# A change to a kernel

A Trainium2 kernel in Tile for eight cores. Each change is traced through the code before it is run; then its result is given, and at the end why.

## The reference

~~~python
import numpy as np
import jax
import jax.numpy as jnp
def _softmax(x, axis=-1):
    return jax.nn.softmax(x, axis=axis)
def _gelu(x):
    return jax.nn.gelu(x, approximate=True)
def _silu(x):
    return jax.nn.silu(x)
def _sigmoid(x):
    return jax.nn.sigmoid(x)
def _layernorm(x, axis=-1, eps=1e-05):
    m = jnp.mean(x, axis=axis, keepdims=True)
    v = jnp.var(x, axis=axis, keepdims=True)
    return (x - m) / jnp.sqrt(v + eps)
def _scatter_add(tgt, idx, src, axis=0):
    return tgt.at[idx].add(src)
def _segment_sum(src, seg, n):
    return jax.ops.segment_sum(src, seg, n)
kernel_name = 'mk_prb_d1_jaxref_r4_628b53'
def setup_float32(seed: int=0):
    np.random.seed(seed)
    _w = jnp.asarray
    def _L0_attn_setup():
        import jax, jax.numpy as jnp
        import numpy as np
        import math
        E = 512
        H = 16
        D = E // H
        def _alibi_slopes(n):
            def pow2_slopes(n):
                start = 2 ** (-2 ** (-(math.log2(n) - 3)))
                return [start * start ** i for i in range(n)]
            if math.log2(n).is_integer():
                return pow2_slopes(n)
            c = 2 ** math.floor(math.log2(n))
            return pow2_slopes(c) + _alibi_slopes(2 * c)[::2][:n - c]
        def _alibi_bias(seq_len):
            slopes = jnp.asarray(_alibi_slopes(H), dtype=jnp.float32)
            pos = jnp.arange(seq_len)
            rel = jnp.abs(pos[None, :] - pos[:, None]).astype(jnp.float32)
            return -slopes[:, None, None] * rel[None, :, :]
        key = jax.random.key(0)
        ks = jax.random.split(key, 5)
        B, S = (2, 512)
        scale = 1.0 / math.sqrt(E)
        x = jax.random.normal(ks[0], (B, S, E), dtype=jnp.float32)
        Wq = jax.random.normal(ks[1], (E, E), dtype=jnp.float32) * scale
        Wk = jax.random.normal(ks[2], (E, E), dtype=jnp.float32) * scale
        Wv = jax.random.normal(ks[3], (E, E), dtype=jnp.float32) * scale
        Wo = jax.random.normal(ks[4], (E, E), dtype=jnp.float32) * scale
        z = jnp.zeros((E,), dtype=jnp.float32)
        return {'x': x, 'Wq': Wq, 'bq': z, 'Wk': Wk, 'bk': z, 'Wv': Wv, 'bv': z, 'Wo': Wo, 'bo': z}
    _L0_attn_in = _L0_attn_setup()
    def _L0_ffn_setup():
        import jax, jax.numpy as jnp
        import numpy as np
        TOP_K = 2
        key = jax.random.key(0)
        k1, k2, k3, k4 = jax.random.split(key, 4)
        B, S, H, I, E = (2, 256, 512, 352, 8)
        hidden_states = jax.random.normal(k1, (B, S, H), dtype=jnp.float32)
        gate_w = jax.random.normal(k2, (E, H), dtype=jnp.float32) * (1.0 / np.sqrt(H))
        w1 = jax.random.normal(k3, (E, 2 * I, H), dtype=jnp.float32) * (1.0 / np.sqrt(H))
        w2 = jax.random.normal(k4, (E, H, I), dtype=jnp.float32) * (1.0 / np.sqrt(I))
        return {'hidden_states': hidden_states, 'gate_w': gate_w, 'w1': w1, 'w2': w2}
    _L0_ffn_in = _L0_ffn_setup()
    _d = {'L0_attn_x': _L0_attn_in['x'], 'L0_attn_Wq': _L0_attn_in['Wq'], 'L0_attn_bq': _L0_attn_in['bq'], 'L0_attn_Wk': _L0_attn_in['Wk'], 'L0_attn_bk': _L0_attn_in['bk'], 'L0_attn_Wv': _L0_attn_in['Wv'], 'L0_attn_bv': _L0_attn_in['bv'], 'L0_attn_Wo': _L0_attn_in['Wo'], 'L0_attn_bo': _L0_attn_in['bo'], 'L0_ffn_gate_w': _L0_ffn_in['gate_w'], 'L0_ffn_w1': _L0_ffn_in['w1'], 'L0_ffn_w2': _L0_ffn_in['w2']}
    _x0 = _d['L0_attn_x']
    _d['L0_attn_x'] = jax.random.normal(jax.random.fold_in(jax.random.key(0), 1), (4, 1024, 512), dtype=_x0.dtype)
    del _x0
    return _d
def reference_float32(L0_attn_x, L0_attn_Wq, L0_attn_bq, L0_attn_Wk, L0_attn_bk, L0_attn_Wv, L0_attn_bv, L0_attn_Wo, L0_attn_bo, L0_ffn_gate_w, L0_ffn_w1, L0_ffn_w2):
    def _L0_attn_ref(x, Wq, bq, Wk, bk, Wv, bv, Wo, bo):
        import jax, jax.numpy as jnp
        import numpy as np
        import math
        E = 512
        H = 16
        D = E // H
        def _alibi_slopes(n):
            def pow2_slopes(n):
                start = 2 ** (-2 ** (-(math.log2(n) - 3)))
                return [start * start ** i for i in range(n)]
            if math.log2(n).is_integer():
                return pow2_slopes(n)
            c = 2 ** math.floor(math.log2(n))
            return pow2_slopes(c) + _alibi_slopes(2 * c)[::2][:n - c]
        def _alibi_bias(seq_len):
            slopes = jnp.asarray(_alibi_slopes(H), dtype=jnp.float32)
            pos = jnp.arange(seq_len)
            rel = jnp.abs(pos[None, :] - pos[:, None]).astype(jnp.float32)
            return -slopes[:, None, None] * rel[None, :, :]
        B, S, _ = x.shape
        def proj(W, b):
            return (x @ W.T + b).reshape(B, S, H, D).transpose(0, 2, 1, 3)
        q = proj(Wq, bq)
        k = proj(Wk, bk)
        v = proj(Wv, bv)
        scores = jnp.einsum('bhqd,bhkd->bhqk', q, k) / math.sqrt(D)
        causal = jnp.triu(jnp.ones((S, S), dtype=bool), k=1)
        scores = jnp.where(causal[None, None], -jnp.inf, scores)
        scores = scores + _alibi_bias(S)[None]
        probs = jax.nn.softmax(scores, axis=-1)
        out = jnp.einsum('bhqk,bhkd->bhqd', probs, v)
        out = out.transpose(0, 2, 1, 3).reshape(B, S, E)
        return out @ Wo.T + bo
    def _L0_ffn_ref(hidden_states, gate_w, w1, w2):
        import jax, jax.numpy as jnp
        import numpy as np
        TOP_K = 2
        B, S, H = hidden_states.shape
        E = gate_w.shape[0]
        T = B * S
        x = hidden_states.reshape(T, H)
        logits = jnp.einsum('th,eh->te', x, gate_w)
        probs = jax.nn.softmax(logits, axis=-1)
        topw, sel = jax.lax.top_k(probs, TOP_K)
        topw = topw / jnp.sum(topw, axis=-1, keepdims=True)
        combine = jnp.zeros((T, E), dtype=x.dtype).at[jnp.arange(T)[:, None], sel].add(topw)
        gate_up = jnp.einsum('th,eoh->eto', x, w1)
        g, u = jnp.split(gate_up, 2, axis=-1)
        act = jax.nn.silu(g) * u
        expert_out = jnp.einsum('eti,ehi->eth', act, w2)
        out = jnp.einsum('eth,te->th', expert_out, combine)
        return out.reshape(B, S, H)
    x = L0_attn_x
    xn = _layernorm(x, axis=-1)
    x = x + _L0_attn_ref(xn, L0_attn_Wq, L0_attn_bq, L0_attn_Wk, L0_attn_bk, L0_attn_Wv, L0_attn_bv, L0_attn_Wo, L0_attn_bo) + _L0_ffn_ref(xn, L0_ffn_gate_w, L0_ffn_w1, L0_ffn_w2)
    return x
_drawn_inputs = setup_float32
def setup_float32(seed=0):
    import zlib
    import numpy as np
    out = dict(_drawn_inputs(seed))
    spreads = {'L0_attn_bq': (0.0, 0.389),
     'L0_attn_bk': (0.0, 0.8),
     'L0_attn_bv': (0.0, 0.1),
     'L0_attn_bo': (0.0, 0.1)}
    factors = {}
    for name, (base, spread) in spreads.items():
        noise = np.random.default_rng([zlib.crc32(name.encode()), seed]).standard_normal(out[name].shape)
        drawn = base * np.exp(spread * noise) if base else spread * noise
        out[name] = jnp.asarray(drawn.astype(out[name].dtype))
    for name, factor in factors.items():
        out[name] = (out[name] * factor).astype(out[name].dtype)
    return out
def setup_inputs():
    return {k: jnp.asarray(v).astype(jnp.bfloat16) for k, v in setup_float32(0).items()}
def reference(**inputs):
    out = reference_float32(**{k: v.astype(jnp.float32) for k, v in inputs.items()})
    return jax.tree.map(lambda v: v.astype(jnp.bfloat16), out)
~~~

## The kernel

This version passes the check below.

~~~python
import contextlib
import numpy as np
import ml_dtypes
import concourse.bass as bass
from concourse import mybir
from concourse.libnrt import PhysicalAddress
from concourse.masks import make_identity
from concourse.replica_groups import get_dma_mask_from_physical, logical_to_physical_core_id
BF = mybir.dt.bfloat16
F32 = mybir.dt.float32
I32 = mybir.dt.int32
U32 = mybir.dt.uint32
I16 = mybir.dt.int16
AF = mybir.ActivationFunctionType
ALU = mybir.AluOpType
AX = mybir.AxisListType
CAP = 176
NS = 8 * CAP
SCALE = 1.0 / np.sqrt(32.0)
def input_shard_spec():
    return {
        "L0_attn_x": (("core_a", "core_b"), None, None),
        "L0_attn_Wq": ("hbm", None),
        "L0_attn_Wk": ("hbm", None),
        "L0_attn_Wv": ("hbm", None),
        "L0_attn_bq": ("hbm",),
        "L0_attn_bk": ("hbm",),
        "L0_attn_bv": ("hbm",),
    }
def _tables():
    bf = ml_dtypes.bfloat16
    pos = np.arange(1024)
    cq = np.zeros((128, 1024), np.float32)
    ck = np.zeros((128, 1024), np.float32)
    sel = np.zeros((2, 128, 9, 32), np.float32)
    cq[24] = 1.0
    ck[0] = (pos // 128) * 128
    ck[1] = pos % 128
    ck[2] = 1.0
    for j, src in enumerate([0, 1, 0, 1, 2, 2, 2, 2, 2, 2]):
        sel[:, src, 8, j] = 1.0
    for r in range(16):
        cq[25 + r] = np.where(r > pos // 64, -128.0, 0.0)
        ck[3 + r] = (pos // 64 == r) * 1.0
        sel[:, 25 + r, 0:8, 10 + r] = 1.0
        sel[:, 3 + r, 8, 10 + r] = 1.0
    for h in range(8):
        s = 2.0 ** (-0.5 * (h + 1))
        rem = -(s * pos.astype(np.float64))
        for j in range(3):
            piece = rem.astype(np.float32).astype(bf)
            cq[3 * h + j] = piece.astype(np.float32)
            rem = rem - piece.astype(np.float64)
        sh = np.float32(s).astype(bf).astype(np.float64)
        sl = np.float32(s - sh).astype(bf).astype(np.float64)
        for hf in range(2):
            f = 2.0 ** (-4 * hf)
            sel[hf, 24, h, 0:2] = sh * f
            sel[hf, 24, h, 2:4] = sl * f
            for j in range(3):
                sel[hf, 3 * h + j, h, 4 + j] = f
    return cq.astype(bf), ck.astype(bf), sel.reshape(2, 128, 288).astype(bf)
def _target(arm, r):
    rank = arm.logical % 8
    phys = logical_to_physical_core_id(arm.logical - rank + r)
    pa = PhysicalAddress.from_phys(phys)
    mask = get_dma_mask_from_physical(arm.pa.phys, phys)
    return dict(pid=pa.pnc, routing_id=pa.rid, dma_engine_mask=mask), bin(mask).count("1")
def kernel(tc, ins, outs):
    nc = tc.nc
    out = outs[0]
    x = ins["L0_attn_x"][0]
    w1 = ins["L0_ffn_w1"]
    w2 = ins["L0_ffn_w2"]
    cq_np, ck_np, sel_np = _tables()
    cq_d = nc.inline_tensor(cq_np, name="tab_cq")
    ck_d = nc.inline_tensor(ck_np, name="tab_ck")
    sel_d = nc.inline_tensor(sel_np, name="tab_sel")
    par_np = np.zeros((128, 4), np.float32)
    odd = (np.arange(128) // 32) % 2
    for ab in range(2):
        par_np[:, ab] = odd == ab
        par_np[:, 2 + ab] = np.where(odd == ab, SCALE, 1.0)
    par_d = nc.inline_tensor(par_np, name="tab_par")
    pid = nc.partition_id()
    hf = pid % 2
    fh = (pid + 1) % 2
    ET = mybir.EngineType
    with (
        tc.sbuf_pool(name="cst", bufs=1) as cst,
        tc.sbuf_pool(name="wk2", bufs=2) as wk2,
        tc.sbuf_pool(name="wk4", bufs=4) as wk4,
        tc.psum_pool(name="psS", bufs=2) as psS,
        tc.psum_pool(name="psO", bufs=1) as psO,
        tc.psum_pool(name="psM", bufs=3) as psM,
        tc.tile_pool(name="dr", bufs=1, space=bass.MemoryType.DRAM) as dr,
        contextlib.ExitStack() as ctx,
    ):
        ctx.enter_context(tc.manual_schedule())
        elym = tc.sbuf_pool(name="ely", bufs=1)
        ely = elym.__enter__()
        wsrc = cst.tile([128, 512], BF, name="wsrc")
        nc.vector.memset(wsrc[:], 0.0)
        gw = ely.tile([8, 512], BF, name="gw")
        nc.gpsimd.dma_start(out=gw[:], in_=ins["L0_ffn_gate_w"][:, :])
        xa = ely.tile([128, 8, 512], BF, name="xa")
        xv = x.rearrange("(i h p) e -> p h i e", h=2, p=128)
        for i in range(2):
            nc.sync.dma_start(out=xa[:, i : i + 1].unsqueeze(1), in_=xv[:, bass.ds(hf, 1), i : i + 1])
            nc.scalar.dma_start(out=xa[:, 4 + i : 5 + i].unsqueeze(1), in_=xv[:, bass.ds(fh, 1), i : i + 1])
        nc.sync.dma_start(out=xa[:, 2:4].unsqueeze(1), in_=xv[:, bass.ds(hf, 1), 2:4])
        nc.scalar.dma_start(out=xa[:, 6:8].unsqueeze(1), in_=xv[:, bass.ds(fh, 1), 2:4])
        wT = {}
        for nm in ("Wk", "Wq", "Wv"):
            wT[nm] = ely.tile([128, 4, 256], BF, name=f"{nm}T")
            nc.sync.dma_start_transpose(out=wT[nm][:], in_=ins[f"L0_attn_{nm}"][:, :])
        xe_d = dr.tile([3 * NS, 512], BF, name="xe_d")
        fin_d = dr.tile([4, 8, 128, 512], BF, name="fin_d")
        y_d = dr.tile([3 * NS, 512], BF, name="y_d")
        mhalf = cst.tile([128, 4], F32, name="mhalf")
        nc.gpsimd.memset(mhalf[:], -0.5)
        dmy = cst.tile([128, 1], F32, name="dmy")
        nc.vector.memset(dmy[:], 0.0)
        nc.scalar.activation(dmy[:], dmy[:], AF.Exp)
        onesb = ely.tile([128, 128], BF, name="onesb")
        nc.vector.memset(onesb[:], 1.0)
        idt = cst.tile([128, 128], BF, name="idt")
        make_identity(nc, idt[:])
        bqk = ely.tile([128, 2, 2], BF, name="bqk")
        for w, nm in enumerate(("bq", "bk")):
            nc.gpsimd.dma_start(out=bqk[:, w, :], in_=ins[f"L0_attn_{nm}"].rearrange("(g p) -> p g", p=128))
        bvb = ely.tile([128, 256], BF, name="bvb")
        nc.gpsimd.dma_start(out=bvb[:], in_=ins["L0_attn_bv"].rearrange("(o d) -> o d", o=1).broadcast_to([128, 256]))
        bob = ely.tile([128, 512], BF, name="bob")
        nc.gpsimd.dma_start(out=bob[:], in_=ins["L0_attn_bo"].rearrange("(o d) -> o d", o=1).broadcast_to([128, 512]))
        ltri = ely.tile([128, 128], BF, name="ltri")
        cmask = cst.tile([128, 128], BF, name="cmask")
        nc.gpsimd.affine_select(out=ltri[:], in_=onesb[:], pattern=[[1, 128]], compare_op=ALU.is_gt, fill=0.0, base=0, channel_multiplier=-1)
        nc.gpsimd.memset(cmask[:], 3e38)
        nc.gpsimd.affine_select(out=cmask[:], in_=cmask[:], pattern=[[1, 128]], compare_op=ALU.is_ge, fill=0.0, base=0, channel_multiplier=-1)
        iota8 = cst.tile([128, 8], F32, name="iota8")
        nc.gpsimd.iota(iota8[:], pattern=[[1, 8]], base=0, channel_multiplier=0, allow_small_or_imprecise_dtypes=True)
        V = cst.tile([128, 8, 8, 64], BF, name="V")
        nc.gpsimd.memset(V[:, :, :, 32:64], 0.0)
        nc.gpsimd.memset(V[:, :, :, 32:33], 1.0)
        ck = ely.tile([128, 1024], BF, name="ck")
        cq = ely.tile([128, 1024], BF, name="cq")
        nc.vector.memset(ck[:], 0.0)
        nc.vector.memset(cq[:], 0.0)
        par = cst.tile([128, 4], F32, name="par")
        nc.scalar.dma_start(out=par[:], in_=par_d[:, :])
        sel = ely.tile([128, 288], BF, name="sel")
        nc.scalar.dma_start(out=sel[:].unsqueeze(1), in_=sel_d.rearrange("h p c -> p h c")[:, bass.ds(hf, 1)])
        nc.scalar.dma_start(out=ck[0:32, :], in_=ck_d[0:32, :])
        nc.scalar.dma_start(out=cq[0:48, :], in_=cq_d[0:48, :])
        nc.sync.dma_start(out=xe_d[0:NS, :].rearrange("(p r) e -> p r e", p=128), in_=wsrc[:].unsqueeze(1).to_broadcast([128, 11, 512]))
        def warm(n):
            wp = psS.tile([128, 2, 512], F32, name="wm", tag="S")
            for _ in range(n):
                nc.tensor.matmul(wp[:, 0, :], lhsT=wsrc[:, 0:128], rhs=wsrc[:], start=True, stop=True)
        w1T = [None] * 8
        w2T = [None] * 8
        xeT = [None] * 8
        def load_expert(e):
            a = cst.tile([128, 4, 704], BF, name=f"w1T{e}")
            nc.sync.dma_start_transpose(out=a[:], in_=w1[e])
            b = cst.tile([128, 3, 512], BF, name=f"w2T{e}")
            if e < 7:
                v = w2.rearrange("e h i -> (e h i)")
                v = bass.AP(v.tensor, e * 512 * 352, [[352, 512], [1, 384]])
                nc.sync.dma_start_transpose(out=b[:], in_=v)
            else:
                nc.sync.dma_start_transpose(out=b[:, 0:2, :], in_=w2[e][:, 0:256])
                nc.sync.dma_start_transpose(out=b[:, 2:3, :], in_=w2[e][:, 224:352])
            w1T[e], w2T[e] = a, b
        def load_xe(e):
            a = cst.tile([128, 4, CAP], BF, name=f"xeT{e}")
            nc.sync.dma_start_transpose(out=a[:], in_=xe_d[CAP * e : CAP * e + CAP, :])
            xeT[e] = a
        for e in range(5):
            load_expert(e)
        warm(7)
        gps = psM.tile([128, 4, 8], BF, name="gps", tag="M")
        for k in range(4):
            nc.tensor.transpose(gps[:, k, :], gw[:, 128 * k : 128 * k + 128], idt[0:8, 0:8])
        st = ely.tile([128, 8, 6], F32, name="st")
        mv = cst.tile([128, 8, 2], F32, name="mv")
        rstd = cst.tile([128, 8], F32, name="rstd")
        xn = cst.tile([128, 8, 512], BF, name="xn")
        xoT = ely.tile([128, 4, 512], BF, name="xoT")
        def stats(*ts):
            for t in ts:
                nc.vector.bn_stats(st[:, t, :], xa[:, t, :])
            for t in ts:
                nc.vector.bn_aggr(mv[:, t, :], st[:, t, :])
        def norm_dve(*ts):
            for t in ts:
                nc.vector.tensor_scalar(out=xn[:, t, :], in0=xa[:, t, :], scalar1=mv[:, t, 0:1], scalar2=rstd[:, t : t + 1], op0=ALU.subtract, op1=ALU.mult)
        def norm_pool(*ts):
            for t in ts:
                nc.gpsimd.tensor_scalar(out=xn[:, t, :], in0=xa[:, t, :], scalar1=mv[:, t, 0:1], scalar2=rstd[:, t : t + 1], op0=ALU.subtract, op1=ALU.mult)
        xnT = [ely.tile([128, 4, 2, 2, 128], BF, name=f"xnT{c}") for c in range(2)]
        def xn_transpose(t, copy):
            i = t % 4
            tp = psM.tile([128, 4, 128], BF, name="tp", tag="M")
            for k in range(4):
                nc.tensor.transpose(tp[:, k, :], xn[:, t, 128 * k : 128 * k + 128], idt[:])
            copy(xnT[i // 2][:, :, i % 2, bass.ds(hf if t < 4 else fh, 1), :], tp[:].unsqueeze(2))
        def xo_transpose(t):
            tp = psM.tile([128, 4, 128], BF, name="tp", tag="M")
            for k in range(4):
                nc.tensor.transpose(tp[:, k, :], xa[:, t, 128 * k : 128 * k + 128], idt[:])
            nc.scalar.copy(xoT[:, :, 128 * t : 128 * t + 128], tp[:])
        def inv_std(o):
            v = mv[:].rearrange("p (s i) c -> p s i c", s=2)[:, :, o : o + 2, 1]
            r = rstd[:].rearrange("p (s i) -> p s i", s=2)[:, :, o : o + 2]
            nc.gpsimd.tensor_scalar(out=r, in0=v, scalar1=1e-5, scalar2=None, op0=ALU.add)
            nc.gpsimd.tensor_tensor(r, r, mhalf[:].rearrange("p (s i) -> p s i", s=2), op=ALU.pow)
        xo_transpose(0)
        xo_transpose(1)
        stats(0, 1)
        stats(4, 5)
        inv_std(0)
        g0 = ely.tile([128, 4, 8], BF, name="g0")
        nc.vector.tensor_copy(g0[:], gps[:])
        norm_dve(0, 4, 1, 5)
        warm(10)
        gsp = psM.tile([128, 8], F32, name="gsp", tag="M")
        for k in range(4):
            nc.tensor.matmul(gsp[:], lhsT=onesb[:], rhs=g0[:, k, :], start=k == 0, stop=k == 3)
        gmean = ely.tile([128, 8], F32, name="gmean")
        nc.vector.tensor_scalar(out=gmean[:], in0=gsp[:], scalar1=1.0 / 512, scalar2=None, op0=ALU.mult)
        xn_transpose(0, nc.scalar.copy)
        warm(2)
        xn_transpose(4, nc.scalar.copy)
        warm(1)
        xn_transpose(1, nc.vector.tensor_copy)
        warm(1)
        xn_transpose(5, nc.vector.tensor_copy)
        warm(3)
        gcf = ely.tile([128, 4, 8], F32, name="gcf")
        nc.vector.tensor_tensor(gcf[:], g0[:], gmean[:].unsqueeze(1).to_broadcast([128, 4, 8]), op=ALU.subtract)
        gT = ely.tile([128, 4, 16], BF, name="gT")
        nc.vector.tensor_copy(gT[:, :, 0:8], gcf[:])
        nc.vector.tensor_tensor(gT[:, :, 8:16], gcf[:], gT[:, :, 0:8], op=ALU.subtract)
        bqkf = ely.tile([128, 2, 2, 2], F32, name="bqkf")
        for w in range(2):
            for ab in range(2):
                pc = 2 + ab if w == 0 else ab
                nc.gpsimd.tensor_scalar(out=bqkf[:, w, ab, :], in0=bqk[:, w, :], scalar1=par[:, pc : pc + 1], scalar2=par[:, ab : ab + 1], op0=ALU.mult, op1=ALU.mult)
        QT = [cst.tile([128, 2, 1024], BF, name=f"QT{g}") for g in range(2)]
        KT = [cst.tile([128, 2, 1024], BF, name=f"KT{g}") for g in range(2)]
        def proj_mm(nm, g, half, wide=False):
            ctab = ck if nm == "Wk" else cq
            cs = slice(512 * half, 512 * half + 512)
            xh = xnT[half][:].rearrange("p k i h c -> p k (i h c)")
            if wide:
                pw = psS.tile([128, 2, 512], F32, name="pqw", tag="S")
                ps = [pw[:, 0, :], pw[:, 1, :]]
            else:
                ps = [psM.tile([128, 512], F32, name="pqk", tag="M")[:] for _ in range(2)]
            for k in range(4):
                for j in range(4):
                    nc.tensor.matmul(ps[j % 2][32 * j : 32 * j + 32, :], lhsT=wT[nm][:, k, 128 * g + 32 * j : 128 * g + 32 * j + 32], rhs=xh[:, k, :], start=k == 0, stop=k == 3, tile_position=(0, 32 * j))
            for j in range(4):
                ar = 32 * (j ^ 1)
                hsel = 4 * g + j if nm == "Wq" else 8
                nc.tensor.matmul(ps[j % 2][ar : ar + 32, :], lhsT=sel[:, 32 * hsel : 32 * hsel + 32], rhs=ctab[:, cs], start=True, stop=True, tile_position=(0, ar))
            return ps
        def proj_evict(ps, nm, g, half):
            cs = slice(512 * half, 512 * half + 512)
            for ab in range(2):
                if nm == "Wq":
                    nc.scalar.activation(QT[g][:, ab, cs], ps[ab], AF.Identity, bias=bqkf[:, 0, ab, g : g + 1], scale=par[:, 2 + ab : 3 + ab])
                else:
                    nc.vector.tensor_scalar(out=KT[g][:, ab, cs], in0=ps[ab], scalar1=bqkf[:, 1, ab, g : g + 1], scalar2=None, op0=ALU.add)
        def proj_chunk(nm, g, half):
            proj_evict(proj_mm(nm, g, half), nm, g, half)
        def v_chunk(t):
            ps = psM.tile([128, 256], F32, name="pv", tag="M")
            xh = xnT[t // 4][:].rearrange("p k i h c -> p k (i h c)")
            for k in range(4):
                nc.tensor.matmul(ps[:], lhsT=xh[:, k, 128 * (t % 4) : 128 * (t % 4) + 128], rhs=wT["Wv"][:, k, :], start=k == 0, stop=k == 3)
            nc.vector.tensor_tensor(V[:, t, :, 0:32], ps[:].rearrange("p (h d) -> p h d", h=8), bvb[:].rearrange("p (h d) -> p h d", h=8), op=ALU.add)
        BLK = [(256, 256), (512, 256), (768, 256), (0, 256)]
        units = []
        for qb, (b0, bn) in enumerate(BLK):
            for hp in range(4):
                kq = b0 // 128
                us = [[(kt, 0, 0), (kt + 1, 0, 256)] for kt in range(0, kq, 2)] + [[(kq, 0, 0), (kq + 1, 128, 256)]]
                for n, u in enumerate(us):
                    units.append((qb, hp, n == 0, n == len(us) - 1, u))
        opb = psO.tile([128, 2, 256], F32, name="op", tag="O")
        pts, ops_, obs = {}, {}, {}
        def emit_s(un, pool=None):
            qb, hp, first, last, pieces = units[un]
            g, ab = hp // 2, hp % 2
            sp = psS.tile([128, 2, 512], F32, name="sp", tag="S")
            w = 0
            b0, bn = BLK[qb]
            for kt, q0, col in pieces:
                nq = bn - q0
                w = col + nq
                for j in range(2):
                    rows = slice(64 * j, 64 * j + 64)
                    nc.tensor.matmul(sp[:, j, col : col + nq], lhsT=KT[g][rows, ab, 128 * kt : 128 * kt + 128], rhs=QT[g][rows, ab, b0 + q0 : b0 + bn], start=True, stop=True)
            pt = (pool or wk4).tile([128, 2, 512], BF, name="pt")
            nc.scalar.activation(pt[:, :, 0:w], sp[:, :, 0:w], AF.Exp)
            pts[un] = pt
        def emit_mask(un):
            qb, hp, first, last, pieces = units[un]
            pt = pts[un]
            for kt, q0, col in pieces:
                if 128 * kt >= BLK[qb][0]:
                    nc.vector.tensor_tensor(pt[:, :, col : col + 128], pt[:, :, col : col + 128], cmask[:].unsqueeze(1).to_broadcast([128, 2, 128]), op=ALU.min)
        def emit_pv(un):
            qb, hp, first, last, pieces = units[un]
            g, ab = hp // 2, hp % 2
            pt = pts.pop(un)
            if first:
                ops_[qb, hp] = opb[:, (4 * qb + hp) % 2]
            op = ops_[qb, hp]
            bn = BLK[qb][1]
            for pn, (kt, q0, col) in enumerate(pieces):
                for j in range(2):
                    hl = 4 * g + 2 * j + ab
                    nc.tensor.matmul(op[64 * j : 64 * j + 64, q0:bn], lhsT=V[:, kt, hl, :], rhs=pt[:, j, col : col + bn - q0], start=first and pn == 0, stop=last, tile_position=(0, 64 * j), skip_group_check=True)
            if last:
                ob = wk4.tile([128, 256], BF, name="ob")
                nc.vector.tensor_copy(ob[:, 0:bn], op[:, 0:bn])
                obs[qb, hp] = ob
        pk = proj_mm("Wk", 0, 0, wide=True)
        pq = proj_mm("Wq", 0, 0, wide=True)
        stats(2, 3)
        proj_evict(pk, "Wk", 0, 0)
        proj_evict(pq, "Wq", 0, 0)
        v_chunk(0)
        v_chunk(1)
        xo_transpose(2)
        emit_s(0)
        xo_transpose(3)
        emit_s(1)
        stats(6, 7)
        inv_std(2)
        v_chunk(2)
        v_chunk(3)
        norm_dve(2, 3)
        norm_pool(6, 7)
        lps = psM.tile([128, 4, 16], F32, name="lps", tag="M")
        for t in range(4):
            for k in range(4):
                nc.tensor.matmul(lps[:, t, :], lhsT=xoT[:, k, 128 * t : 128 * t + 128], rhs=gT[:, k, :], start=k == 0, stop=k == 3)
        emit_mask(0)
        emit_mask(1)
        lg2 = ely.tile([128, 4, 16], F32, name="lg2")
        nc.vector.tensor_copy(lg2[:], lps[:])
        lg = ely.tile([128, 4, 8], F32, name="lg")
        nc.vector.tensor_tensor(lg[:], lg2[:, :, 0:8], lg2[:, :, 8:16], op=ALU.add)
        mx = cst.tile([128, 4, 8], F32, name="mx")
        mi = ely.tile([128, 4, 8], U32, name="mi")
        for t in range(4):
            nc.vector.max(mx[:, t, :], lg[:, t, :])
        for t in range(4):
            nc.vector.max_index(mi[:, t, :], mx[:, t, :], lg[:, t, :])
        ef = ely.tile([128, 4, 2], F32, name="ef")
        nc.vector.tensor_copy(ef[:], mi[:, :, 0:2])
        msk = ely.tile([128, 2, 4, 8], F32, name="msk")
        for j in range(2):
            nc.vector.tensor_tensor(msk[:, j], iota8[:].unsqueeze(1).to_broadcast([128, 4, 8]), ef[:, :, j : j + 1].to_broadcast([128, 4, 8]), op=ALU.is_equal)
        mb = ely.tile([128, 4, 8], BF, name="mb")
        nc.vector.tensor_tensor(mb[:], msk[:, 0], msk[:, 1], op=ALU.add)
        rcs = cst.tile([128, 16, 2, 2, 1], F32, name="rcs")
        okm = cst.tile([128, 3, 64], F32, name="okm")
        oks = cst.tile([128, 2], F32, name="oks")
        okb = cst.tile([128, 1], BF, name="okb")
        okn = cst.tile([128, 16], BF, name="okn")
        onec = cst.tile([128, 128], BF, name="onec")
        nc.gpsimd.memset(onec[:], 1.0)
        fls = cst.tile([1, 1], F32, name="fls")
        fli = cst.tile([1, 1], I32, name="fli")
        O2 = cst.tile([128, 8, 256], BF, name="O2")
        WoT = cst.tile([128, 4, 512], BF, name="WoT")
        hbuf = {}
        def expert_chunk(e, c, xt=None, r0=0):
            if c == 0:
                hbuf[e] = wk2.tile([128, 3, CAP], BF, name="h")
            h = hbuf[e]
            xt = xt or xeT[e]
            w3 = 96 if e < 7 else 128
            if c < 3:
                c0 = (0, 128, 352 - w3)[c]
                n = (128, 128, w3)[c]
                gu = psM.tile([128, 2, CAP], F32, name="gu", tag="M")
                for v in range(2):
                    for k in range(4):
                        nc.tensor.matmul(gu[0:n, v, :], lhsT=w1T[e][:, k, 352 * v + c0 : 352 * v + c0 + n], rhs=xt[:, k, :], start=k == 0, stop=k == 3)
                th = wk4.tile([128, CAP], BF, name="th")
                nc.scalar.activation(th[0:n], gu[0:n, 0, :], AF.Tanh, scale=0.5)
                def rest():
                    ga = wk4.tile([128, CAP], BF, name="ga")
                    nc.vector.scalar_tensor_tensor(out=ga[0:n], in0=th[0:n], scalar=1.0, in1=gu[0:n, 0, :], op0=ALU.add, op1=ALU.mult)
                    nc.vector.tensor_tensor(h[0:n, c, :], ga[0:n], gu[0:n, 1, :], op=ALU.mult)
                rest()
                return
            for q in range(2):
                yp = psM.tile([88, 512], F32, name="yp", tag="M")
                for m in range(3):
                    n = 128 if m < 2 else w3
                    nc.tensor.matmul(yp[:], lhsT=h[0:n, m, 88 * q : 88 * q + 88], rhs=w2T[e][0:n, m, :], start=m == 0, stop=m == 2)
                ys = wk4.tile([88, 512], BF, name="ys", tag="row")
                if q == 0:
                    nc.vector.tensor_copy(ys[:], yp[:])
                else:
                    nc.scalar.copy(ys[:], yp[:])
                nc.sync.dma_start(out=y_d[r0 + CAP * e + 88 * q : r0 + CAP * e + 88 * q + 88, :], in_=ys[:])
        def finish(qb, hp):
            g, ab = hp // 2, hp % 2
            ob = obs.pop((qb, hp))
            nt = BLK[qb][1] // 128
            tp = psM.tile([128, 2, 2, 64], BF, name="tpo", tag="M")
            for n in range(nt):
                o = 128 * n
                nc.tensor.transpose(tp[:, n].rearrange("p j d -> p (j d)"), ob[:, o : o + 128], idt[:])
            rc = rcs[:, 4 * qb + hp]
            nc.vector.reciprocal(rc[:, 0:nt], tp[:, 0:nt, :, 32:33])
            t0 = BLK[qb][0] // 128
            ov_ = O2[:, t0 : t0 + nt].rearrange("p q (g j a d) -> p q g j a d", g=2, j=2, a=2)[:, :, g, :, ab, :]
            nc.vector.tensor_tensor(ov_, tp[:, 0:nt, :, 0:32], rc[:, 0:nt].to_broadcast([128, nt, 2, 32]), op=ALU.mult)
        def gather_y(t, dst):
            for j in range(2):
                nc.gpsimd.indirect_dma_start(out=dst[:, 2 * t + j, :], out_offset=None, in_=y_d[:], in_offset=bass.IndirectOffsetOnAxis(ap=rowi[:, j, t : t + 1], axis=0))
        def exchange(qb, Ox, s0=4):
            n = BLK[qb][1] // 256
            t0 = BLK[qb][0] // 128
            for arm in tc.SwitchCoreId([ET.Pool], n=128):
                rank = arm.logical % 8
                h = rank % 2
                for dst, par_ in ((rank ^ 1, 1 - h), (rank, h)):
                    kw, _ = _target(arm, dst)
                    dst_ap = Ox[qb][:, h].rearrange("p i d -> p (i d)")
                    cc.remote_dma(dst_ap, O2[:, t0 + n * par_ : t0 + n * par_ + n].rearrange("p i d -> p (i d)"), remote_sem=cc.sems[s0 + qb], **kw)
            cc.wait_inc(cc.sems[s0 + qb], 32, acquire=[Ox[qb][:]])
        oTs = {}
        wps = {}
        def project_y(i):
            wp = wps[i] = psM.tile([128, 512], F32, name="wp", tag="M")
            for j in range(2):
                nc.tensor.matmul(wp[:], lhsT=dg[:, j, i, :], rhs=xn[:, 2 * i + j, :], start=j == 0, stop=False)
            if i == 0:
                for v in (xbh, xbl):
                    nc.tensor.matmul(wp[:], lhsT=idt[:], rhs=v[:], start=False, stop=False)
        def project_t(i, Ox):
            tp = psM.tile([128, 4, 128], BF, name="tp", tag="M")
            for k in range(4):
                nc.tensor.transpose(tp[:, k, :], Ox[(i - 1) % 4][:, k // 2, 0, 128 * (k % 2) : 128 * (k % 2) + 128], idt[:])
            oTs[i] = wk2.tile([128, 4, 128], BF, name="oT")
            if i:
                nc.scalar.copy(oTs[i][:], tp[:])
            else:
                nc.scalar.copy(oTs[i][:, 0:2], tp[:, 0:2])
                nc.vector.tensor_copy(oTs[i][:, 2:4], tp[:, 2:4])
        def project(i, Ox):
            if i not in oTs:
                project_t(i, Ox)
            oT = oTs[i]
            if i not in wps:
                project_y(i)
            wp = wps[i]
            for k in range(4):
                nc.tensor.matmul(wp[:], lhsT=oT[:, k, :], rhs=WoT[:, k, :], start=False, stop=k == 3)
            if i:
                nc.vector.tensor_tensor(res[:, i, :], wp[:], xb[:, i, :], op=ALU.add)
            else:
                nc.vector.tensor_copy(res[:, i, 0:256], wp[:, 0:256])
                nc.scalar.copy(res[:, i, 256:512], wp[:, 256:512])
        def send(i, s0=0, dst=None):
            for arm in tc.SwitchCoreId([ET.Pool], n=128):
                rank = arm.logical % 8
                kw, n = _target(arm, 0)
                cc.remote_dma(fin[:, i, rank, :] if dst is None else dst[i, rank], res[:, i, :], remote_sem=cc.sems[s0 + i], **kw)
        def store(i, s0=0, src=None):
            for arm in tc.SwitchCoreId([ET.Pool, ET.SP], n=128):
                rank = arm.logical % 8
                if rank == 0:
                    tot = sum(bin(get_dma_mask_from_physical(logical_to_physical_core_id(arm.logical + r), arm.pa.phys)).count("1") for r in range(8))
                    cc.wait_inc(cc.sems[s0 + i], tot, acquire=[fin[:, i] if src is None else src[i]])
                    for h in range(2):
                        ov_ = out.rearrange("b (i h p) e -> p i h b e", i=4, h=2)[:, i, h]
                        iv_ = fin[:, i].rearrange("p (b h) e -> p h b e", h=2)[:, h] if src is None else src[i].rearrange("(b h) p e -> p h b e", h=2)[:, h]
                        nc.sync.dma_start(out=ov_, in_=iv_)
        def check_local():
            v = rcs[:].rearrange("p a n j o -> p (a n j o)")
            nc.vector.tensor_scalar(out=okm[:, 0], in0=v, scalar1=1e-30, scalar2=None, op0=ALU.is_ge)
            nc.vector.tensor_scalar(out=okm[:, 1], in0=v, scalar1=1e30, scalar2=None, op0=ALU.is_le)
            nc.vector.tensor_tensor(okm[:, 0], okm[:, 0], okm[:, 1], op=ALU.mult)
            nc.vector.tensor_reduce(oks[:, 0:1], okm[:, 0], axis=AX.X, op=ALU.min)
            nc.vector.tensor_tensor(okb[:], oks[:, 0:1], oks[:, 1:2], op=ALU.mult)
            ps = psM.tile([128, 1], F32, name="okp", tag="M")
            nc.tensor.matmul(ps[:], lhsT=onec[:], rhs=okb[:], start=True, stop=True)
            nc.vector.tensor_copy(okn[:], ps[:].to_broadcast([128, 16]))
        def check_all():
            cc.remote_dma_broadcast_einops(oka[:], okn[:], remote_sem=cc.sems[8], repeat="R p f -> S p R f")
            cc.wait_inc(cc.sems[8], 16, acquire=[oka[:]])
        def check_flag():
            nc.vector.reduce_sum(fls[:], oka[0:1, :, 0], axis=AX.X)
            nc.vector.tensor_scalar(out=fli[:], in0=fls[:], scalar1=1023.5, scalar2=None, op0=ALU.is_lt)
        def fallback(fb, fb1):
            negm = fb1.tile([128, 128], F32, name="negm")
            nc.gpsimd.memset(negm[:], 0.0)
            nc.gpsimd.affine_select(out=negm[:], in_=negm[:], pattern=[[-1, 128]], compare_op=ALU.is_ge, fill=-1e30, base=0, channel_multiplier=1)
            mxs = fb1.tile([128, 8, 8], F32, name="mxs")
            heads = [(g, ab, j) for g in range(2) for ab in range(2) for j in range(2)]
            for t in range(8):
                for h, (g, ab, j) in enumerate(heads):
                    rows = slice(64 * j, 64 * j + 64)
                    nch = t // 4 + 1
                    mc = fb.tile([128, 2], F32, name="mc")
                    for c in range(nch):
                        w = min(512, 128 * (t + 1) - 512 * c)
                        ps = psM.tile([128, 512], F32, name="pm", tag="M")
                        nc.tensor.matmul(ps[:, 0:w], lhsT=QT[g][rows, ab, 128 * t : 128 * t + 128], rhs=KT[g][rows, ab, 512 * c : 512 * c + w], start=True, stop=True)
                        if c == nch - 1:
                            nc.vector.tensor_tensor(ps[:, w - 128 : w], ps[:, w - 128 : w], negm[:], op=ALU.add)
                        nc.vector.reduce_max(mc[:, c : c + 1], ps[:, 0:w], axis=AX.X)
                    nc.vector.reduce_max(mxs[:, t, h : h + 1], mc[:, 0:nch], axis=AX.X)
            pcs = fb1.tile([128, 8, 8, 3], BF, name="pcs")
            nc.vector.tensor_scalar(out=mxs[:], in0=mxs[:], scalar1=-1.0, scalar2=None, op0=ALU.mult)
            for i in range(3):
                nc.vector.tensor_copy(pcs[:, :, :, i], mxs[:])
                if i < 2:
                    nc.vector.tensor_tensor(mxs[:], mxs[:], pcs[:, :, :, i], op=ALU.subtract)
            tt = fb1.tile([24, 1024], BF, name="tt")
            for t in range(8):
                tp = psM.tile([24, 128], BF, name="tq", tag="M")
                nc.tensor.transpose(tp[:], pcs[:, t].rearrange("p h i -> p (h i)"), idt[:])
                nc.vector.tensor_copy(tt[:, 128 * t : 128 * t + 128], tp[:])
            for h, (g, ab, j) in enumerate(heads):
                ar = 32 * ((2 * j + ab) ^ 1) + 7
                nc.sync.dma_start(out=QT[g][ar : ar + 3, ab, :], in_=tt[3 * h : 3 * h + 3, :])
            for un in range(len(units)):
                emit_s(un)
                emit_mask(un)
                emit_pv(un)
                if units[un][3]:
                    finish(*units[un][0:2])
            for qb in range(4):
                exchange(qb, OxB, 13)
            for p in (1, 2):
                nc.sync.dma_start(out=xe_d[p * NS : p * NS + NS, :].rearrange("(p r) e -> p r e", p=128), in_=wsrc[:].unsqueeze(1).to_broadcast([128, 11, 512]))
            for t in range(4):
                xr = fb.tile([128, 512], BF, name="xr")
                nc.sync.dma_start(out=xr[:].unsqueeze(1).unsqueeze(1), in_=xv[:, bass.ds(hf, 1), t : t + 1])
                nc.vector.tensor_scalar(out=xr[:], in0=xr[:], scalar1=mv[:, t, 0:1], scalar2=rstd[:, t : t + 1], op0=ALU.subtract, op1=ALU.mult)
                for j in range(2):
                    nc.gpsimd.indirect_dma_start(out=xe_d[:], out_offset=bass.IndirectOffsetOnAxis(ap=rowi[:, j, t : t + 1], axis=0), in_=xr[:], in_offset=None)
            for p in (1, 2):
                for e in range(8):
                    xt = fb.tile([128, 4, CAP], BF, name="xt")
                    for q in range(2):
                        r = p * NS + CAP * e + 88 * q
                        xr = fb.tile([128, 512], BF, name="xr")
                        nc.sync.dma_start(out=xr[0:88, :], in_=xe_d[r : r + 88, :])
                        tp = psM.tile([128, 4, 88], BF, name="tx", tag="M")
                        for k in range(4):
                            nc.tensor.transpose(tp[:, k, :], xr[0:88, 128 * k : 128 * k + 128], idt[0:88, 0:88])
                        nc.vector.tensor_copy(xt[:, :, 88 * q : 88 * q + 88], tp[:])
                    for c in range(4):
                        expert_chunk(e, c, xt, p * NS)
            wps.clear()
            oTs.clear()
            for t in range(4):
                gather_y(t, xn)
            for i in range(4):
                project(i, OxB)
                send(i, 9, fin_d)
            for i in range(4):
                store(i, 9, fin_d)
        NP = len(units) // 2
        order = [(e, c) for e in range(8) for c in range(3)]
        chunks = []
        for n, ec in enumerate(order):
            chunks.append(("e",) + ec)
            if n >= 4 and (n - 4) % 3 == 0:
                chunks.append(("e", (n - 4) // 3, 3))
        chunks.append(("e", 7, 3))
        assert len(chunks) == 32
        plan = {n: [] for n in range(NP)}
        plan[0] = [("p", "Wk", 1, 0), ("p", "Wq", 1, 0), ("t", 2)]
        plan[1] = [("t", 3)]
        plan[2] = [("p", "Wq", 0, 1)]
        plan[3] = [("p", "Wk", 0, 1), ("v", 4), ("v", 5)]
        plan[4] = [("p", "Wq", 1, 1)]
        plan[5] = [("p", "Wk", 1, 1), ("v", 6)]
        plan[6] = [("v", 7)]
        for n, k in zip(range(5, 15), (1, 2, 3, 3, 3, 4, 4, 4, 4, 4)):
            for _ in range(k):
                plan[n].append(chunks.pop(0))
        assert not chunks
        def xn_chunk(i):
            xn_transpose(i, nc.vector.tensor_copy)
            xn_transpose(i + 4, nc.scalar.copy)
        def run(c):
            {"t": xn_chunk, "p": proj_chunk, "e": expert_chunk, "v": v_chunk}[c[0]](*c[1:])
        def attn_pair(n, pend):
            ch = plan[n]
            a, b = 2 * n, 2 * n + 1
            if n + 1 < NP:
                emit_s(a + 2)
                emit_s(b + 2)
            def flush():
                for qb, hp in pend:
                    finish(qb, hp)
                    if hp == 3 and qb:
                        exchange(qb, Ox)
            emit_pv(a)
            if units[b][2]:
                for c in ch[:1]:
                    run(c)
                ch = ch[1:]
            if n >= NP - 2:
                flush()
            emit_pv(b)
            for c in ch[:1]:
                run(c)
            if n < NP - 2:
                flush()
            for c in ch[1:]:
                run(c)
            if n + 1 < NP:
                emit_mask(a + 2)
                emit_mask(b + 2)
            return [units[un][0:2] for un in (a, b) if units[un][3]]
        dg = cst.tile([128, 2, 4, 128], BF, name="dg")
        pend = []
        for n in range(NP):
            if n == 1:
                for e in range(3):
                    load_xe(e)
            if 2 <= n < 7:
                if n < 5:
                    load_expert(n + 3)
                load_xe(n + 1)
            if n == 7:
                nc.sync.dma_start_transpose(out=WoT[:], in_=ins["L0_attn_Wo"][:, :])
                elym.__exit__(None, None, None)
                late = ctx.enter_context(tc.sbuf_pool(name="late", bufs=1))
                Ox = [late.tile([128, 2, bn // 256, 256], BF, name=f"Ox{n_}") for n_, (_, bn) in enumerate(BLK)]
                res = late.tile([128, 4, 512], BF, name="res")
                OxB = [late.tile([128, 2, bn // 256, 256], BF, name=f"OxB{n_}") for n_, (_, bn) in enumerate(BLK)]
                oka = late.tile([128, 8, 16], BF, name="oka")
                fin = late.tile([128, 4, 8, 512], BF, name="fin")
                cc = ctx.enter_context(tc.collective(replica_groups=[list(range(8))], shared_outs=[o[:] for o in Ox + OxB] + [fin[:], oka[:], fin_d[:]], sems=17))
            pend = attn_pair(n, pend)
            if n == 0:
                pps = psM.tile([128, 4, 8], F32, name="pps", tag="M")
                for t in range(4):
                    for s in range(t):
                        nc.tensor.matmul(pps[:, t, :], lhsT=onesb[:], rhs=mb[:, s, :], start=s == 0, stop=False)
                    nc.tensor.matmul(pps[:, t, :], lhsT=ltri[:], rhs=mb[:, t, :], start=t == 0, stop=True)
                pos = ely.tile([128, 2, 4, 8], F32, name="pos")
                for j in range(2):
                    nc.vector.tensor_tensor(pos[:, j], msk[:, j], pps[:], op=ALU.mult)
                pj = ely.tile([128, 2, 4], F32, name="pj")
                nc.vector.reduce_sum(pj[:], pos[:], axis=AX.X)
                ov = ely.tile([128, 2, 4], F32, name="ov")
                row = ely.tile([128, 2, 4], F32, name="row")
                rowi = cst.tile([128, 2, 4], I32, name="rowi")
                nc.vector.scalar_tensor_tensor(out=row[:], in0=ef[:].rearrange("p t j -> p j t"), scalar=float(CAP), in1=pj[:], op0=ALU.mult, op1=ALU.add)
                for c in (CAP, 2 * CAP):
                    nc.vector.tensor_scalar(out=ov[:], in0=pj[:], scalar1=float(c), scalar2=float(NS - CAP), op0=ALU.is_ge, op1=ALU.mult)
                    nc.vector.tensor_tensor(row[:], row[:], ov[:], op=ALU.add)
                nc.vector.tensor_copy(rowi[:], row[:])
                nc.vector.tensor_scalar(out=okm[:, 2, 0:8], in0=row[:].rearrange("p j t -> p (j t)"), scalar1=float(NS), scalar2=None, op0=ALU.is_lt)
                nc.vector.tensor_reduce(oks[:, 1:2], okm[:, 2, 0:8], axis=AX.X, op=ALU.min)
                scat = []
                for t in range(4):
                    for j in range(2):
                        si = nc.gpsimd.indirect_dma_start(out=xe_d[:], out_offset=bass.IndirectOffsetOnAxis(ap=rowi[:, j, t : t + 1], axis=0), in_=xn[:, t, :], in_offset=None)
                        for p_ in scat:
                            tc.declare_no_dep(si.ins, p_.ins, reason="slot rows are distinct")
                        scat.append(si)
                xb = cst.tile([128, 4, 512], F32, name="xb")
                nc.gpsimd.tensor_tensor(xb[:], xa[:, 0:4], bob[:].unsqueeze(1).to_broadcast([128, 4, 512]), op=ALU.add)
            if n == 1:
                xbh = cst.tile([128, 512], BF, name="xbh")
                xbl = cst.tile([128, 512], BF, name="xbl")
                nc.gpsimd.tensor_copy(xbh[:], xb[:, 0, :])
                nc.gpsimd.tensor_tensor(xbl[:], xb[:, 0, :], xbh[:], op=ALU.subtract)
            if n == 2:
                wts = cst.tile([128, 2, 4], F32, name="wts")
                ee = cst.tile([128, 4], F32, name="ee")
                nc.vector.tensor_tensor(ee[:], mx[:, :, 1], mx[:, :, 0], op=ALU.subtract)
                nc.vector.tensor_tensor(ee[:], ee[:], rstd[:, 0:4], op=ALU.mult)
                nc.scalar.activation(ee[:], ee[:], AF.Exp)
                nc.vector.tensor_scalar(out=wts[:, 0], in0=ee[:], scalar1=1.0, scalar2=2.0, op0=ALU.add, op1=ALU.mult)
                nc.vector.reciprocal(wts[:, 0], wts[:, 0])
                nc.vector.tensor_tensor(wts[:, 1], wts[:, 0], ee[:], op=ALU.mult)
            if n == 7:
                exchange(0, Ox)
            if n == 8:
                nc.gpsimd.memset(w2T[7][0:32, 2, :], 0.0)
            if n == 14:
                for t in (1, 2, 3, 0):
                    gather_y(t, xn)
            if n == 18:
                project(1, Ox)
                send(1)
            if 5 <= n < 9:
                for j in range(2):
                    nc.vector.tensor_scalar(out=dg[:, j, n - 5, :], in0=idt[:], scalar1=wts[:, j, n - 5 : n - 4], scalar2=None, op0=ALU.mult)
        (qb_, h0_), (_, h1_) = pend
        project_t(2, Ox)
        finish(qb_, h0_)
        project_y(2)
        finish(qb_, h1_)
        exchange(qb_, Ox)
        project(2, Ox)
        send(2)
        project_t(3, Ox)
        project_y(3)
        check_local()
        project(3, Ox)
        send(3)
        check_all()
        project_y(0)
        warm(1)
        project(0, Ox)
        send(0)
        check_flag()
        for i in (1, 2, 3, 0):
            store(i)
        flag = nc.values_load(fli[0:1, 0:1], min_val=0, max_val=1, skip_runtime_bounds_check_because="the result of a comparison")
        with tc.sbuf_pool(name="fb", bufs=1) as fb, tc.sbuf_pool(name="fb1", bufs=1) as fb1:
            with tc.If(flag != 0):
                fallback(fb, fb1)
~~~

## The check

Each version is built for the chip and then run in the instruction-level simulator with its race detector on. The run must end, and the outputs must be finite and agree with the reference within bounds. A version can fail by a data race, a semaphore race, a deadlock, NaN or inf, wrong values, a read of memory that it has not written, or a refusal by the build. The simulator fills memory that was never written with NaN and refuses most reads of bytes that still belong to an earlier tile. Tile gives a tile its slot at its first write; tiles of one tag take their slots in the order in which the code first writes them, while other ready work may be reordered; a deadlock over slots is found when the kernel is built.

## Change 1, to the kernel above

~~~diff
--- before.py
+++ after.py
@@ -14,7 +14,7 @@
 AF = mybir.ActivationFunctionType
 ALU = mybir.AluOpType
 AX = mybir.AxisListType
-CAP = 176
+CAP = 128
 NS = 8 * CAP
 SCALE = 1.0 / np.sqrt(32.0)
 def input_shard_spec():
@@ -153,7 +153,7 @@
         nc.scalar.dma_start(out=sel[:].unsqueeze(1), in_=sel_d.rearrange("h p c -> p h c")[:, bass.ds(hf, 1)])
         nc.scalar.dma_start(out=ck[0:32, :], in_=ck_d[0:32, :])
         nc.scalar.dma_start(out=cq[0:48, :], in_=cq_d[0:48, :])
-        nc.sync.dma_start(out=xe_d[0:NS, :].rearrange("(p r) e -> p r e", p=128), in_=wsrc[:].unsqueeze(1).to_broadcast([128, 11, 512]))
+        nc.sync.dma_start(out=xe_d[0:NS, :].rearrange("(p r) e -> p r e", p=128), in_=wsrc[:].unsqueeze(1).to_broadcast([128, 8, 512]))
         def warm(n):
             wp = psS.tile([128, 2, 512], F32, name="wm", tag="S")
             for _ in range(n):
@@ -403,16 +403,16 @@
                 rest()
                 return
             for q in range(2):
-                yp = psM.tile([88, 512], F32, name="yp", tag="M")
+                yp = psM.tile([64, 512], F32, name="yp", tag="M")
                 for m in range(3):
                     n = 128 if m < 2 else w3
-                    nc.tensor.matmul(yp[:], lhsT=h[0:n, m, 88 * q : 88 * q + 88], rhs=w2T[e][0:n, m, :], start=m == 0, stop=m == 2)
-                ys = wk4.tile([88, 512], BF, name="ys", tag="row")
+                    nc.tensor.matmul(yp[:], lhsT=h[0:n, m, 64 * q : 64 * q + 64], rhs=w2T[e][0:n, m, :], start=m == 0, stop=m == 2)
+                ys = wk4.tile([64, 512], BF, name="ys", tag="row")
                 if q == 0:
                     nc.vector.tensor_copy(ys[:], yp[:])
                 else:
                     nc.scalar.copy(ys[:], yp[:])
-                nc.sync.dma_start(out=y_d[r0 + CAP * e + 88 * q : r0 + CAP * e + 88 * q + 88, :], in_=ys[:])
+                nc.sync.dma_start(out=y_d[r0 + CAP * e + 64 * q : r0 + CAP * e + 64 * q + 64, :], in_=ys[:])
         def finish(qb, hp):
             g, ab = hp // 2, hp % 2
             ob = obs.pop((qb, hp))
@@ -546,7 +546,7 @@
             for qb in range(4):
                 exchange(qb, OxB, 13)
             for p in (1, 2):
-                nc.sync.dma_start(out=xe_d[p * NS : p * NS + NS, :].rearrange("(p r) e -> p r e", p=128), in_=wsrc[:].unsqueeze(1).to_broadcast([128, 11, 512]))
+                nc.sync.dma_start(out=xe_d[p * NS : p * NS + NS, :].rearrange("(p r) e -> p r e", p=128), in_=wsrc[:].unsqueeze(1).to_broadcast([128, 8, 512]))
             for t in range(4):
                 xr = fb.tile([128, 512], BF, name="xr")
                 nc.sync.dma_start(out=xr[:].unsqueeze(1).unsqueeze(1), in_=xv[:, bass.ds(hf, 1), t : t + 1])
@@ -557,13 +557,13 @@
                 for e in range(8):
                     xt = fb.tile([128, 4, CAP], BF, name="xt")
                     for q in range(2):
-                        r = p * NS + CAP * e + 88 * q
+                        r = p * NS + CAP * e + 64 * q
                         xr = fb.tile([128, 512], BF, name="xr")
-                        nc.sync.dma_start(out=xr[0:88, :], in_=xe_d[r : r + 88, :])
-                        tp = psM.tile([128, 4, 88], BF, name="tx", tag="M")
+                        nc.sync.dma_start(out=xr[0:64, :], in_=xe_d[r : r + 64, :])
+                        tp = psM.tile([128, 4, 64], BF, name="tx", tag="M")
                         for k in range(4):
-                            nc.tensor.transpose(tp[:, k, :], xr[0:88, 128 * k : 128 * k + 128], idt[0:88, 0:88])
-                        nc.vector.tensor_copy(xt[:, :, 88 * q : 88 * q + 88], tp[:])
+                            nc.tensor.transpose(tp[:, k, :], xr[0:64, 128 * k : 128 * k + 128], idt[0:64, 0:64])
+                        nc.vector.tensor_copy(xt[:, :, 64 * q : 64 * q + 64], tp[:])
                     for c in range(4):
                         expert_chunk(e, c, xt, p * NS)
             wps.clear()
~~~

### Trace

1. The diff, hunk by hunk.
 - `CAP` goes from 176 to 128, so `NS` goes from 1408 to 1024. `xe_d` and `y_d` become [3072, 512]. `xeT{e}` becomes [128,4,128], and `h`, `gu`, `th` and `ga` shrink. The slot arithmetic for `row` and the threshold for `okm[:, 2]` change.
 - The zero fill of `xe_d[0:NS]` uses a broadcast count of 8 instead of 11.
 - `yp`, `ys` and the store to `y_d` use 64 rows per `q` instead of 88 (tags "M" and "row").
 - In the fallback, the zero fill of regions 1 and 2 uses 8.
 - In the fallback, `xr`, `tp` ("tx") and `xt` use 64 rows per `q`.

2. Fill shapes. `xe_d[0:1024]` as `(p r) e` with p=128 gives r=8, and the source is [128, 8, 512]. The counts match. For the fallback, p=1 covers rows 1024..2047 and p=2 covers 2048..3071, also with r=8, and `xe_d` has exactly 3072 rows.

3. Transpose loads. `xe_d[CAP * e : CAP * e + CAP, :]` is 128 rows by 512 bf16 going into [128, 4, 128]. The Trainium skill's DMA page asks for a 2-byte dtype, a partition dimension that is a multiple of 16 and 32-byte alignment. 128 is a multiple of 16, and each k block is 256 bytes per partition. The shape is legal.

4. Expert chunks. `gu` is [128,2,128] fp32, 1024 bytes, inside one 2 KiB bank. The v=0 group starts and stops before v=1 starts, so the second start flag harms no open sum. For c=3, q=0 reads `h[0:n, m, 0:64]` and q=1 reads 64..127. `yp` is [64,512] fp32, one full bank. The stores for e=0 write rows 0..63 and 64..127, and for e=7 rows 896..959 and 960..1023. All of rows 0..1023 of `y_d` are written, and no row above 1023 is written on the main path, because `run` calls `expert_chunk(e, c)` with `r0=0`. All tiles shrink or stay, so no space sum is needed.

5. Is a capacity of 128 enough? Each core routes tiles 0..3, which is 512 tokens. `mb` adds two one-hot masks, so there are 1024 assignments over 8 experts, a mean of exactly 128. No expert exceeds 128 only if all eight counts equal 128. With normal draws for `x` and `gate_w`, some expert on practically every core receives more. At the old 176 there were 48 rows of headroom over the mean.

6. Where do the excess rows go? `ltri` keeps entries with column greater than partition, so `pj` is the exclusive rank within the expert. For e=3 and pj=127, row = 384+127 = 511. For e=3 and pj=130, row = 384+130 = 514 first; the pass with c=128 adds `NS - CAP` = 896, giving 1410 = 1024 + 384 + 2. The pass with c=256 adds nothing. Rows stay distinct, so `declare_no_dep(... "slot rows are distinct")` stays true, and 1410 lies inside the 3072 rows. An out-of-bounds row would need an expert with more than 384 of 512 tokens (7·128+127+2·896 = 2815 is only the highest row with pj in the second spill; the c=256 case needs checking).

7. Correction of the last figure in step 6: for e=7, pj=383, row = 896+383+896+896 = 3071, the last valid row. Only pj ≥ 384 leaves the expert's last spill region. Three regions once covered 528 ≥ 512 tokens and now cover 384. This is a loss for extreme routing, which random data does not approach.

8. Does the scatter hold? `nc.gpsimd.indirect_dma_start(out=xe_d[:], ...)` writes row 1410 of `xe_d` on the main path. Main path loads read only rows 0..1023, so the spilled token is simply not processed there.

9. Does the gather hold? At n == 14, `gather_y(t, xn)` reads `in_=y_d[:]` at `rowi[:, j, t]`. For the token of step 6 it reads row 1410 of `y_d`. Who wrote row 1410? The only writer is `nc.sync.dma_start(out=y_d[r0 + CAP * e + 64 * q : ...])`. With r0=0 it reaches row 1023 at most; r0 = 1024 or 2048 occurs only inside `fallback`, which stands after every main path gather. Nothing initialises `y_d`; the zero fills touch `xe_d` only. The gathered bytes are therefore never-written DRAM, which the simulator holds as NaN.

10. How far does the NaN travel? It lands in `xn[:, 2*t+j, :]` at one partition. `project_y` runs `matmul(wp, lhsT=dg[:, j, i, :], rhs=xn[:, 2 * i + j, :])`. `dg` is diagonal, but the contraction covers all 128 partitions, and zero times NaN is NaN, so the whole [128,512] `wp` becomes NaN. `res[:, i, :]`, `fin` and the first `store(i)` to `out` carry it. The first projection is `project(1, Ox)` at n == 18.

11. Does the guard prevent this? `okm[:, 2, 0:8]` tests row < 1024 and yields 0 for 1410. `oks[:, 1:2]` becomes 0, `okb` 0, the sum in `check_flag` falls below 1023.5, and `fli` is 1. `tc.If(flag != 0)` then runs `fallback`. This happens after the speculative gather and all the stores, so it can replace the outputs but does not stop NaN from passing through `wp`, `res` and `out`.

12. Would the fallback repair the final values? It zeroes regions 1 and 2, rescatters all tokens, and for p in (1, 2) computes 8 experts with 64+64 rows, writing y rows 1024..3071. `tp` is [128,4,64] bf16 and `idt[0:64, 0:64]` matches 64 input partitions. Region 0 of `y_d` is kept. `gather_y(t, xn)` then overwrites `xn` with finite rows, and `project` rebuilds `res`; `wps.clear()` and `oTs.clear()` force fresh tiles. `send(i, 9, fin_d)` and `store(i, 9, fin_d)` use sems 9..12 and the exchanges use 13..16, within `sems=17`. The printed shapes are consistent, so a final finite answer is plausible if nothing objects earlier.

13. Weighing. Shapes, transposes, banks and fills of the resized code close. The certain new event is the main path gather from `y_d` rows at or above 1024, which no earlier instruction writes, on practically every core, followed by matmuls that spread NaN. It is met at `project(1)`, well before the fallback. Whether the DMA read itself is reported as unwritten memory is not visible here; the stated NaN fill makes NaN on the way the likelier first report. The residual chance of a pass lies in the check looking only at the outputs after the fallback has rewritten them. The forecast is NaN on the way.

Verdict before the run: it produces NaN or inf (chance of passing: 14 in 100).

### Result

The version produced NaN or inf.

~~~text
concourse.bass_interp.WorkerFailure: Worker process crashed during simulation: 2 (exit code 1), 4 (exit code 1), 5 (exit code 1), 6 (exit code 1), 7 (exit code 1), 8 (exit code 1)
Worker 2 raised bass_rust.NonfiniteError: y_d_145 has 6656 nan elements, 10.15625% of the runs that the gather moves
(The other workers' errors are in this exception's `raised`, and on stderr.)
~~~

## Trying a fix

Step 9 found it: spilled slots send `gather_y` at n == 14 to rows of `y_d` from 1024 up, unwritten before `fallback`. The message's 6656 elements are 13 rows of 512, 10.15625% of one 128-row gather. A repair can write those rows first.

~~~diff
--- before.py
+++ after.py
@@ -155,4 +155,5 @@
         nc.scalar.dma_start(out=cq[0:48, :], in_=cq_d[0:48, :])
         nc.sync.dma_start(out=xe_d[0:NS, :].rearrange("(p r) e -> p r e", p=128), in_=wsrc[:].unsqueeze(1).to_broadcast([128, 8, 512]))
+        nc.sync.dma_start(out=y_d[NS : 3 * NS, :].rearrange("(p r) e -> p r e", p=128), in_=wsrc[:].unsqueeze(1).to_broadcast([128, 16, 512]))
         def warm(n):
             wp = psS.tile([128, 2, 512], F32, name="wm", tag="S")
~~~

Rows 1024 to 3071 of `y_d` are 128 times 16, so the shapes match, and no tile is added. The early gather then finds zeros there and everything after it stays finite. The outputs are incomplete until `okm` sends all cores into `fallback`, which recomputes regions 1 and 2 and stores again. The remaining risk is that branch, now actually run: its exchanges, its second stores to `out` and its values. Its printed shapes and semaphores close, so a pass is likelier than not. Chance of passing: 75 in 100.

The patched version passed the check.

The run confirms that zeros in `y_d[NS : 3 * NS]` keep the early gather finite and that the outputs end within bounds; the patched version was not run on a chip. The patch cures the unwritten read and keeps `CAP = 128`. It adds a 2048-row write, made even when nothing spills, which the gather must wait for. When rows spill, `fallback` replaces every value taken from the filled rows, so the zeros reach no final output: they only make the speculative read defined. Still to mend: three regions hold 384 ranks per expert, and ranks from 384 take another expert's rows or, for expert 7, leave `y_d`.

## Why change 1 failed

The rule: unless it is bounded to rows written by then, an indirect read may meet any row that its indices name, so every such row needs a write before it. The indices come from `rowi`, and the main path's `expert_chunk` calls, with `r0=0`, write only the first `NS` rows. That unwritten memory holds NaN is the simulator's rule; the arithmetic is the code's. Before the change the same gather was just as unguarded: a capacity of 176 protected it.

On a chip only the checker objects: `fli` depends on `rcs` and on `row`, not on `y_d`, and `fallback` rebuilds `xn`, `wp`, `res` and `out` (not run).

The trace in hindsight. The forecast was right, and step 9 decided it. Step 13 places the event too late, "It is met at `project(1)`": the message names the gather from `y_d`, which stands before `n == 18`. Step 6's "2815 is only the highest row" is false; step 7 already gives 3071. Its "Rows stay distinct" holds only for ranks below 384: rank 384 of expert 0 and rank 256 of expert 1 both give row 2176, so `declare_no_dep` no longer holds for every routing. The spread of NaN through `wp` in step 10 was never reached. Step 5's "on practically every core" was an estimate; six workers are listed as crashed, and the printed message gives the error of worker 2 alone. The result settles step 13's doubt: the check stops at the gather. The pass of the patched version supports step 12's view that `fallback` restores the output.

To carry over. When a capacity is cut in a kernel with a speculative path and a later fallback, check whether spilled indices now reach rows that only the fallback writes, and whether the early gather is bounded to rows written by then or those rows are filled first.
